# A change to a kernel

A Trainium2 kernel in raw Bass. Each change is traced through the code before it is run; then its result is given, and at the end why.

## The inputs

The reference program's inputs, by name, type and shape:

~~~text
x: float32 [8, 256, 256]
ctx_1024: float32 [8, 120, 256]
L0_xattn_Wq: float32 [256, 512]
L0_xattn_Wkv: float32 [256, 1024]
L0_xattn_null_kv: float32 [2, 64]
L0_xattn_ln_q_g: float32 [512]
L0_xattn_ln_q_b: float32 [512]
L0_xattn_ln_out_g: float32 [512]
L0_xattn_ln_out_b: float32 [512]
L0_xattn_Wout: float32 [512, 256]
L0_ffn_norm_weight: float32 [256]
L0_ffn_router_w: float32 [8, 256]
L0_ffn_router_b: float32 [8]
L0_ffn_fc1_w: float32 [8, 1024, 256]
L0_ffn_fc1_b: float32 [8, 1024]
L0_ffn_fc2_w: float32 [8, 256, 1024]
L0_ffn_fc2_b: float32 [8, 256]
~~~

## The kernel

This version passes the check below. Parts that the changes do not touch are left out, as marked.

~~~python
from contextlib import ExitStack
import concourse.bass as bass
from concourse import mybir
ALU = mybir.AluOpType
ACT = mybir.ActivationFunctionType
AX = mybir.AxisListType
F32 = mybir.dt.float32
F32R = mybir.dt.float32r
BF16 = mybir.dt.bfloat16
I32 = mybir.dt.int32
U32 = mybir.dt.uint32
P = 128
EPS = 1e-5
TOP_BIT = 30
FAR = 999.0
def steps(eng, n, stages, extra={}):
    lag = max(l for l, _ in stages)
    head = lag + 2
    pairs = (n - max(0, *(-l for l, _ in stages)) - head) // 2
    assert all(i < head or i >= head + 2 * max(pairs, 0) for i in extra)
    def step(i):
        for l, stage in stages:
            if 0 <= i - l < n:
                stage(i - l, (i - l) % 2, (i - l) // 2)
        if i in extra:
            extra[i]()
    for i in range(head):
        step(i)
    if pairs > 1:
        with eng.Fori(0, pairs) as j:
            for h in range(2):
                for l, stage in stages:
                    first = head + h - l
                    stage(2 * j + first, first % 2, j + first // 2)
    else:
        pairs = 0
    for i in range(head + 2 * pairs, n + lag):
        step(i)
def at_least(eng, sem, value):
    if isinstance(value, int) and value <= 0:
        return
    eng.wait_ge(sem, value)
def wait_apart(eng, sem, value, passes):
    at_least(eng, sem, value)
    if not isinstance(value, int):
        eng.sem_inc(passes)
def xattn_experts(nc, a, out, xn_dram):
    NB, NX, H = 8, 256, 256
    M = a["ctxT"].shape[-1]
    M1 = M + 1
    INNER = a["wq"].shape[-1]
    HEADS, HD = 8, INNER // 8
    C = INNER // P
    KH = H // P
    T = NB * NX
    NT = T // P
    E = a["w1T"].shape[0]
    FF = a["w1T"].shape[-1]
    FC = FF // P
    CAP = T // E
    CS = CAP // P
    ET = E * NT
    AHEAD = 3
    assert ET == P and CS == 2
    ctx = ExitStack()
    with ctx:
        def sb(name, shape, dt=F32):
            return ctx.enter_context(nc.sbuf_tensor(name, shape, dt))
        attention = ExitStack()
        def sba(name, shape, dt=F32):
            return attention.enter_context(nc.sbuf_tensor(name, shape, dt))
        def pb(name):
            return ctx.enter_context(nc.psum_tensor(name, [P, 512], F32))
        def sem(name):
            return ctx.enter_context(nc.semaphore(name))
        def sem2(name):
            return [sem(name + "_even"), sem(name + "_odd")]
# ... lines 78 to 135 left out
        w1 = sb("w1", [P, KH, FF])
        w2 = sb("w2", [P, FC, H])
        w1_hi = sb("w1_hi", [P, 2, KH, FF], F32R)
        w1_lo = sb("w1_lo", [P, 2, KH, FF], F32R)
        w2_hi = sb("w2_hi", [P, 2, FC, H], F32R)
        w2_lo = sb("w2_lo", [P, 2, FC, H], F32R)
        wk = sba("wk", [P, KH, INNER])
        wv = sba("wv", [P, KH, INNER])
        wq = sba("wq", [P, KH, INNER])
        wo = sba("wo", [P, C, H])
        bow = sba("bow", [P, C, P])
        gq = sba("gq", [P, INNER])
        bq = sba("bq", [P, INNER])
        wqsum = sba("wqsum", [P, KH])
        wqmean = sba("wqmean", [P, KH])
        cT = sba("cT", [P, 2 + AHEAD, KH, M])
        nkmax0 = sba("nkmax0", [P, 2, C])
        nkmax = sba("nkmax", [P, 2, C])
        nulld = sba("nulld", [P, 2, C])
        kexp = sba("kexp", [P, 2, C, M1])
        ksum = sba("ksum", [P, 2, C])
        krec = sba("krec", [P, 2, C])
        keT = sba("keT", [M1, INNER])
        vs = sba("vs", [M1, 2, INNER])
        kv = sba("kv", [P, NB, C, P])
        xT = sba("xT", [P, 2, KH, P])
        xs = sba("xs", [P, 2, H])
        xr = sba("xr", [P, 2, H])
        statx = sba("statx", [P, 2, 6])
        squares = sba("squares", [P, 2, INNER], BF16)
        sumsq = sba("sumsq", [P, 2, 1])
        stato = sba("stato", [P, 2, 6])
        mvx = sba("mvx", [P, 2, 2])
# ... lines 169 to 192 left out
        bank = [pb(f"bank{i}") for i in range(8)]
        s_wk = sem("s_wk")
        s_wv = sem("s_wv")
# ... lines 196 to 199 left out
        s_mean = sem("s_mean")
        s_wqsum = sem("s_wqsum")
        s_wqc = sem("s_wqc")
        s_const = sem("s_const")
        s_ctx = sem2("s_ctx")
        s_ctx_first = [sem(f"s_ctx_first{b}") for b in range(AHEAD)]
        s_k = sem("s_k")
        s_v = sem("s_v")
        s_kneg = sem("s_kneg")
        s_kexp = sem("s_kexp")
        s_vs = sem("s_vs")
        s_keT = sem("s_keT")
        s_keTs = sem("s_keTs")
        s_ctxkv = sem("s_ctxkv")
        s_ksum = sem("s_ksum")
        s_kv = sem("s_kv")
        s_x = sem2("s_x")
        s_xr = sem2("s_xr")
        s_eps = sem("s_eps")
        s_sq = sem("s_sq")
        s_var = sem("s_var")
        s_q = sem("s_q")
        s_rq = sem("s_rq")
        s_u = sem("s_u")
# ... lines 224 to 272 left out
        s_hml = sem("s_hml")
        s_y = sem("s_y")
        s_yb = sem("s_yb")
        s_ys = sem("s_ys")
        s_sc = sem2("s_sc")
        s_pass_dve, s_pass_pool, s_pass_sp = sem("s_pass_dve"), sem("s_pass_pool"), sem("s_pass_sp")
        def ctx_of(b, p):
            return cT[:, 2 + b if isinstance(b, int) and b < AHEAD else p]
        G = FC // 2
        def quarter(w, p, j):
            w = w[:] if p is None else w[:, p]
            rows, cols = w.shape[1], w.shape[2]
            if rows == KH:
                return w[:, j // 2, (j % 2) * (cols // 2):(j % 2 + 1) * (cols // 2)]
            return w[:, 2 * j:2 * j + 2, :]
        def bcast(ap, n):
            return ap.rearrange("(a n) -> a n", a=1).to_broadcast([P, n])
        PREP_BIAS = 1 + C
        PREP_MEAN = PREP_BIAS + KH + 1
        PREP_GAIN = PREP_MEAN + C
        PREP_DONE = PREP_GAIN + 1 + KH + C
        CONSTS = 9
        SM_PROB = 5
        ROUNDS = TOP_BIT // 2
        masks = bank[4][:, :].bitcast(BF16)
        SEL_RANKS, SEL_DONE = 2, 14
        def bit_counted(k):
            return 2 + 6 * k + 3
        BIT_MASKS = bit_counted(ROUNDS - 1) + 5
# ... lines 302 to 308 left out
        def _(sp):
            def ctx_load(b):
                if b >= AHEAD + 2:
                    sp.wait_ge(s_v, b - 1)
                into = ctx_of(b, b % 2)
                sp.dma_start(into, a["ctxT"][b]).then_inc(s_ctx_first[b] if b < AHEAD else s_ctx[b % 2], 16)
            def w_load(e, p, r):
                wait_apart(sp, s_w1l, 4 * e, s_pass_sp)
                sp.dma_start(w1[:], a["w1T"][e]).then_inc(s_w1, 16)
                wait_apart(sp, s_w2l, 4 * e, s_pass_sp)
                sp.dma_start(w2[:], a["w2T"][e]).then_inc(s_w2, 16)
            def x_load(t, p, r):
                wait_apart(sp, s_eps, 3 * (t - 1), s_pass_sp)
                wait_apart(sp, s_q, t - 1, s_pass_sp)
                sp.dma_start(xT[:, p], a["xT"][r][:, :, p * P:(p + 1) * P]).then_inc(s_x[p], 16)
                sp.dma_start(xs[:, p], a["x"][r][p * P:(p + 1) * P, :]).then_inc(s_x[p], 16)
            ctx_load(0)
            sp.dma_start(wk[:], a["wk"]).then_inc(s_wk, 16)
            sp.dma_start(nullk[:], a["nullk"]).then_inc(s_wk, 16)
            sp.dma_start(ident, a["ident"]).then_inc(s_ident, 16)
            sp.dma_start(wv[:], a["wv"]).then_inc(s_wv, 16)
            for p in range(2):
                sp.dma_start(vs[M:M1, p, :], a["nullv"]).then_inc(s_wv, 16)
            ctx_load(1)
            ctx_load(2)
            for dst, src in middle:
                sp.dma_start(dst, src).then_inc(s_mid, 16)
            for b in range(3, AHEAD + 2):
                ctx_load(b)
            for t in range(2):
                x_load(t, t, 0)
            for dst, src in late:
                sp.dma_start(dst, src).then_inc(s_late, 16)
            for b in range(AHEAD + 2, NB):
                ctx_load(b)
            w_load(0, 0, 0)
            def xr_load(t, p, r):
                wait_apart(sp, s_x1, t - 1, s_pass_sp)
                sp.dma_start(xr[:, p], a["x"][r][p * P:(p + 1) * P, :]).then_inc(s_xr[p], 16)
            def x1_store(t, p, r):
                wait_apart(sp, s_x1, t + 1, s_pass_sp)
                sp.dma_start(out[r][p * P:(p + 1) * P, :], x1[:, p]).then_inc(s_x1st[p], 16)
            def xn_store(t, p, r):
                wait_apart(sp, s_xn, t + 1, s_pass_sp)
                sp.dma_start(xn_dram[r][p * P:(p + 1) * P, :], xn[:, p]).then_inc(s_xnst[p], 16)
            steps(sp, NT, [(0, lambda t, p, r: None if isinstance(t, int) and t < 2 else x_load(t, p, r)),
                           (5, xr_load), (7, x1_store), (8, xn_store)])
            steps(sp, E - 1, [(0, lambda e, p, r: w_load(e + 1, 1 - p, r + p))])
        @block.tensor
        def _(pe):
            K, V, TK, CKV = bank[0], bank[1], bank[2], bank[3]
            mean_q, mean_o, bias_o = bank[4], bank[5], bank[6]
            def k_and_v(b, p, r):
                if isinstance(b, int) and b == 0:
                    pe.wait_ge(s_wk, 32)
                if isinstance(b, int) and b < AHEAD:
                    pe.wait_ge(s_ctx_first[b], 16)
                else:
                    pe.wait_ge(s_ctx[p], 16 * (r - 1 + p))
                at_least(pe, s_kexp, b)
                for c in range(C):
                    for k in range(KH):
                        mm = pe.matmul(K[:, c * M:(c + 1) * M], wk[:, k, c * P:(c + 1) * P], ctx_of(b, p)[:, k, :],
                                       start=(k == 0), stop=(k == KH - 1))
                mm.then_inc(s_k, 1)
                if isinstance(b, int) and b == 0:
                    pe.wait_ge(s_wv, 48)
                at_least(pe, s_vs, b)
                for k in range(KH):
                    mm = pe.matmul(V[0:M, :], ctx_of(b, p)[:, k, :], wv[:, k, :], start=(k == 0),
                                   stop=(k == KH - 1))
                mm.then_inc(s_v, 1)
            def k_turn(b, p, r):
                if isinstance(b, int) and b == 0:
                    pe.wait_ge(s_ident, 16)
                pe.wait_ge(s_kexp, b + 1)
                at_least(pe, s_keTs, b)
                for c in range(C):
                    mm = pe.transpose(TK[0:M1, c * P:(c + 1) * P], kexp[:, p, c, :], ident)
                mm.then_inc(s_keT, 1)
            def k_times_v(b, p, r):
                pe.wait_ge(s_keTs, b + 1)
                pe.wait_ge(s_vs, b + 1)
                at_least(pe, s_kv, b)
                for c in range(C):
                    mm = pe.matmul(CKV[:, c * P:(c + 1) * P], keT[:, c * P:(c + 1) * P],
                                   vs[:, p, c * P:(c + 1) * P], start=True, stop=True)
                mm.then_inc(s_ctxkv, 1)
            def query_mean():
                pe.wait_ge(s_mid, 16 * len(middle))
                for k in range(KH):
                    mm = pe.matmul(mean_q[:, 0:INNER], ones, wq[:, k, :], start=(k == 0), stop=(k == KH - 1))
                mm.then_inc(s_mean, 1)
            def bias_row():
                pe.wait_ge(s_prep, PREP_BIAS)
                for c in range(C):
                    mm = pe.matmul(bias_o[:, 0:H], bow[:, c, :], wo[:, c, :], start=(c == 0), stop=(c == C - 1))
                mm.then_inc(s_mean, 1)
            def output_mean():
                pe.wait_ge(s_prep, PREP_GAIN)
                for c in range(C):
                    mm = pe.matmul(mean_o[:, 0:H], ones, wo[:, c, :], start=(c == 0), stop=(c == C - 1))
                mm.then_inc(s_mean, 1)
            steps(pe, NB, [(1, k_turn), (0, k_and_v), (1, k_times_v)],
                  {1: query_mean, 2: bias_row, NB: output_mean})
            Q, O = bank[0:2], bank[2:4]
            TQ, TO, W, X = bank[4:8]
            def queries(t, p, r):
                pe.wait_ge(s_x[p], 32 * (r + 1))
                at_least(pe, s_u, t - 1)
                for k in range(KH):
                    mm = pe.matmul(Q[p][:, :], xT[:, p, k, :], wq[:, k, :], start=(k == 0), stop=(k == KH - 1))
                mm.then_inc(s_q, 1)
            def q_turn(t, p, r):
                pe.wait_ge(s_qe, t + 1)
                at_least(pe, s_qTs, t)
                for c in range(C):
                    mm = pe.transpose(TQ[:, c * P:(c + 1) * P], zq[:, p, c * P:(c + 1) * P], ident)
                mm.then_inc(s_qT, 1)
            def attend(t, p, r):
                pe.wait_ge(s_qTs, t + 1)
                if isinstance(t, int) and t < 2:
                    pe.wait_ge(s_kv, NB)
                at_least(pe, s_os, t - 1)
                for c in range(C):
                    mm = pe.matmul(O[p][:, c * P:(c + 1) * P], qT[:, c * P:(c + 1) * P], kv[:, r, c, :],
                                   start=True, stop=True)
                mm.then_inc(s_o, 1)
            def o_turn(t, p, r):
                pe.wait_ge(s_os, t + 1)
                at_least(pe, s_oTs, t)
                for c in range(C):
                    mm = pe.transpose(TO[:, c * P:(c + 1) * P], os_[:, p, c * P:(c + 1) * P], ident)
                mm.then_inc(s_oT, 1)
            def project(t, p, r):
                if isinstance(t, int) and t == 0:
                    pe.wait_ge(s_prep, PREP_DONE)
                pe.wait_ge(s_oTs, t + 1)
                at_least(pe, s_x1, t)
                for c in range(C):
                    mm = pe.matmul(W[:, 0:H], oT[:, c * P:(c + 1) * P], wo[:, c, :],
                                   start=(c == 0), stop=(c == C - 1))
                mm.then_inc(s_w, 1)
            def xn_turn(t, p, r):
                pe.wait_ge(s_xn, t + 1)
                at_least(pe, s_logit, t)
                for k in range(KH):
                    mm = pe.transpose(X[:, k * P:(k + 1) * P], xn[:, p, k * P:(k + 1) * P], ident)
                mm.then_inc(s_xnT, 1)
            def route(t, p, r):
                pe.wait_ge(s_xnTs, t + 1)
                for k in range(KH):
                    mm = pe.matmul(X[:, H:H + E], xnT[:, k * P:(k + 1) * P], rw[:, k, :],
                                   start=(k == 0), stop=(k == KH - 1))
                mm.then_inc(s_lg, 1)
            pe.wait_ge(s_kexp, NB)
            pe.wait_ge(s_vs, NB)
            pe.wait_ge(s_wqc, KH)
            steps(pe, NT, [(4, o_turn), (0, queries), (7, xn_turn), (3, attend), (2, q_turn), (7, route),
                           (4, project)])
            SEL = bank[0]
# ... lines 470 to 484 left out
            LIST, XE = bank[0], bank[1]
            HB, Y = bank[2:6], bank[6:8]
            def lists(e, p, r):
                pe.wait_ge(s_oh, (NT + 1) * (e + 1))
                at_least(pe, s_idx, 4 * e)
                for s in range(CS):
                    for t in range(NT):
                        mm = pe.matmul(LIST[:, 5 * s:5 * s + 5], onehot[:, t, s * P:(s + 1) * P],
                                       fields[:, t, :],
                                       start=(t == 0), stop=(t == NT - 1))
                mm.then_inc(s_il, 1)
            def xe_turn(e, p, r):
                pe.wait_ge(s_xe[p], 32 * (r + 1))
                at_least(pe, s_xes, KH * e)
                for s in range(CS):
                    for k in range(KH):
                        mm = pe.transpose(XE[:, k * CAP + s * P:k * CAP + (s + 1) * P],
                                          xe[:, p, s, k * P:(k + 1) * P], ident)
                mm.then_inc(s_xeT, 1)
# ... lines 504 to 533 left out
            stages += [(1, lambda e, p, r, g=g: second(g, e, p)) for g in range(G // 2)]
            stages += [(0, xe_turn)]
            stages += [(1, lambda e, p, r, g=g: second(g, e, p)) for g in range(G // 2, G)]
            steps(pe, E, stages)
        @block.vector
        def _(dve):
            K, CKV = bank[0], bank[3]
            mean_q, mean_o, bias_o = bank[4], bank[5], bank[6]
            dve.wait_ge(s_wk, 32)
            dve.tensor_scalar(nnullk[:], nullk[:], -1.0, None, ALU.mult).then_inc(s_prep, 1)
            dve.wait_ge(s_prep, 1)
            def bias_operands():
                dve.wait_ge(s_mid, 16 * len(middle))
                for c in range(C):
                    dve.tensor_scalar(bow[:, c, :], ones, bo[:, c:c + 1], float(NX), ALU.mult, ALU.mult)\
                       .then_inc(s_prep, 1)
            def centre_queries():
                dve.wait_ge(s_mean, 1)
                for k in range(KH):
                    dve.tensor_tensor(wq[:, k, :], wq[:, k, :], mean_q[:, 0:INNER], ALU.subtract)\
                       .then_inc(s_prep, 1)
            def gain_output():
                dve.wait_ge(s_wqsum, 1 + KH)
                dve.tensor_scalar(wqmean[:], wqsum[:], -1.0 / INNER, None, ALU.mult).then_inc(s_prep, 1)
                dve.wait_ge(s_mean, 2)
                for c in range(C):
                    dve.tensor_scalar(wo[:, c, :], wo[:, c, :], go[:, c:c + 1], None, ALU.mult)\
                       .then_inc(s_prep, 1)
            def centre_output():
                dve.tensor_copy(bout[:], bias_o[:, 0:H]).then_inc(s_prep, 1)
                for k in range(KH):
                    dve.tensor_scalar(rw[:, k, :], rw[:, k, :], nw[:, k:k + 1], None, ALU.mult)\
                       .then_inc(s_prep, 1)
                dve.wait_ge(s_mean, 3)
                for c in range(C):
                    dve.scalar_tensor_tensor(out=wo[:, c, :], in0=mean_o[:, 0:H], scalar=-float(NX) / INNER,
                                             in1=wo[:, c, :], op0=ALU.mult, op1=ALU.add).then_inc(s_prep, 1)
            def k_max(b, p, r):
                dve.wait_ge(s_k, b + 1)
                at_least(dve, s_kexp, b - 1)
                dve.tensor_reduce(nkmax0[:, p, :], K[:, 0:C * M].rearrange("q (c m) -> q c m", c=C), AX.X,
                                  ALU.max, negate=True).then_inc(s_kneg, 1)
                dve.wait_ge(s_kneg, 3 * b + 1)
                dve.tensor_tensor(nkmax[:, p, :], nkmax0[:, p, :], nnullk[:], ALU.min).then_inc(s_kneg, 1)
                dve.wait_ge(s_kneg, 3 * b + 2)
                dve.tensor_tensor(nulld[:, p, :], nkmax[:, p, :], nullk[:], ALU.add).then_inc(s_kneg, 1)
            def kv_scale(b, p, r):
                if isinstance(b, int) and b == 0:
                    dve.wait_ge(s_const, CONSTS)
                dve.wait_ge(s_kexp, b + 1)
                dve.tensor_tensor(ksum[:, p, :], ksum[:, p, :], kexp[:, p, :, M], ALU.add).then_inc(s_ksum, 1)
                dve.wait_ge(s_ksum, 2 * b + 1)
                dve.reciprocal(krec[:, p, :], ksum[:, p, :]).then_inc(s_ksum, 1)
# ... lines 587 to 590 left out
                    ins = dve.scalar_tensor_tensor(
                        out=kv[part, b, :, part],
                        in0=CKV[part, :].rearrange("q (c d) -> q c d", c=C)[:, :, part], scalar=8.0,
                        in1=krec[part, p, :].unsqueeze(2).to_broadcast([HD, C, HD]),
                        op0=ALU.mult, op1=ALU.mult)
                ins.then_inc(s_kv, 1)
            steps(dve, NB, [(0, k_max), (1, kv_scale)],
                  {1: bias_operands, 2: centre_queries, NB - 1: gain_output, NB: centre_output})
            Q, O = bank[0:2], bank[2:4]
            W, X = bank[6:8]
            heads = "q (h d) -> q h d"
            def x_stats(t, p, r):
                dve.wait_ge(s_x[p], 32 * (r + 1))
                dve.bn_stats(statx[:, p, :], xs[:, p, :]).then_inc(s_eps, 1)
            def x_aggr(t, p, r):
                wait_apart(dve, s_eps, 3 * t + 1, s_pass_dve)
                dve.bn_aggr(mvx[:, p, :], statx[:, p, :]).then_inc(s_eps, 1)
            def x_eps(t, p, r):
                dve.wait_ge(s_eps, 3 * t + 2)
                dve.tensor_scalar(epsx[:, p, :], mvx[:, p, 1:2], EPS, EPS, ALU.add, ALU.mult).then_inc(s_eps, 1)
            def q_var(t, p, r):
                dve.wait_ge(s_sq, t + 1)
                dve.wait_ge(s_eps, 3 * t + 3)
                at_least(dve, s_rq, t - 1)
                dve.scalar_tensor_tensor(out=varq[:, p, :], in0=sumsq[:, p, :], scalar=1.0 / INNER,
                                         in1=epsx[:, p, :], op0=ALU.mult, op1=ALU.add).then_inc(s_var, 1)
            def q_norm(t, p, r):
                dve.wait_ge(s_rq, t + 1)
                at_least(dve, s_qT, t - 1)
                dve.scalar_tensor_tensor(out=zq[:, p, :], in0=Q[p][:, :], scalar=rq[:, p, :], in1=gq[:],
                                         op0=ALU.mult, op1=ALU.mult).then_inc(s_u, 1)
            def q_max(t, p, r):
                dve.wait_ge(s_zb, t + 1)
                at_least(dve, s_qe, t - 1)
                dve.tensor_reduce(nqmax[:, p, :], zq[:, p, :].rearrange(heads, d=HD), AX.X, ALU.max, negate=True)\
                   .then_inc(s_qmax, 1)
            def q_rec(t, p, r):
                dve.wait_ge(s_qe, t + 1)
                dve.reciprocal(qrec[:, p, :], qsum[:, p, :]).then_inc(s_qrec, 1)
            def o_scale(t, p, r):
                dve.wait_ge(s_o, t + 1)
                dve.wait_ge(s_qrec, t + 1)
                at_least(dve, s_oT, t - 1)
                at_least(dve, s_ro, t - 1)
                dve.tensor_tensor(os_[:, p, :].rearrange(heads, d=HD), O[p][:, :].rearrange(heads, d=HD),
                                  qrec[:, p, :].unsqueeze(2).to_broadcast([P, HEADS, HD]), ALU.mult)\
                   .then_inc(s_os, 1)
            def o_stats(t, p, r):
                dve.wait_ge(s_os, t + 1)
                dve.bn_stats(stato[:, p, :], os_[:, p, :]).then_inc(s_ostat, 1)
            def o_aggr(t, p, r):
                wait_apart(dve, s_ostat, 3 * t + 1, s_pass_dve)
                dve.bn_aggr(mvo[:, p, :], stato[:, p, :]).then_inc(s_ostat, 1)
            def o_var(t, p, r):
                dve.wait_ge(s_ostat, 3 * t + 2)
                dve.tensor_scalar(varo[:, p, :], mvo[:, p, 1:2], EPS, None, ALU.add).then_inc(s_ostat, 1)
            def residual(t, p, r):
                dve.wait_ge(s_w, t + 1)
                dve.wait_ge(s_ro, t + 1)
                dve.wait_ge(s_xb, t + 1)
                at_least(dve, s_r1, 2 * (t - 1))
                at_least(dve, s_xn, t - 1)
                at_least(dve, s_x1st[p], 16 * r)
                dve.scalar_tensor_tensor(out=x1[:, p, :], in0=W[:, 0:H], scalar=ro[:, p, :], in1=xr[:, p, :],
                                         op0=ALU.mult, op1=ALU.add).then_inc(s_x1, 1)
            def x1_stats(t, p, r):
                dve.wait_ge(s_x1, t + 1)
                dve.bn_stats(stat1[:, p, :], x1[:, p, :]).then_inc(s_x1stat, 1)
            def x1_aggr(t, p, r):
                wait_apart(dve, s_x1stat, 3 * t + 1, s_pass_dve)
                dve.bn_aggr(mv1[:, p, :], stat1[:, p, :]).then_inc(s_x1stat, 1)
            def x1_var(t, p, r):
                dve.wait_ge(s_x1stat, 3 * t + 2)
                dve.tensor_scalar(var1[:, p, :], mv1[:, p, 1:2], 1.0 + EPS, EPS * EPS, ALU.mult, ALU.add)\
                   .then_inc(s_x1stat, 1)
            def take_logits(t, p, r):
                dve.wait_ge(s_lg, t + 1)
                dve.tensor_tensor(logit[:, :, t], X[:, H:H + E],
                                  rb[:], ALU.add).then_inc(s_logit, 1)
# ... lines 670 to 727 left out
            def one_hots(e, tiles):
                at_least(dve, s_il, e)
                for t in tiles:
                    dve.tensor_scalar(onehot[:, t, :], slotsb[:], slot[:, bass.ds(e * NT + t, 1)], None,
                                      ALU.is_equal).then_inc(s_oh, 1)
            def take_fields(e, p, r):
                at_least(dve, s_il, e)
                dve.tensor_copy(fields[:], list5[:, bass.ds(e * NT, NT), :]).then_inc(s_oh, 1)
# ... lines 736 to 764 left out
            LIST, XE, Y = bank[0], bank[1], bank[6:8]
            def take_lists(e, p, r):
                dve.wait_ge(s_il, e + 1)
                at_least(dve, s_ys, CS * (e - 1))
                dve.tensor_copy(listed[:, p, :, :], LIST[:, 0:5 * CS].rearrange("q (s f) -> q s f", f=5))\
                   .then_inc(s_idx, 1)
                dve.wait_ge(s_idx, 4 * e + 1)
                dve.tensor_tensor(idx[:, p, :], listed[:, p, :, 0], listed[:, p, :, 1], ALU.add).then_inc(s_idx, 1)
                dve.tensor_tensor(ghm[:, p, :], listed[:, p, :, 2], listed[:, p, :, 3], ALU.add).then_inc(s_idx, 1)
                dve.wait_ge(s_idx, 4 * e + 3)
                dve.tensor_tensor(ge[:, p, :], ghm[:, p, :], listed[:, p, :, 4], ALU.add).then_inc(s_idx, 1)
            def xe_low(e, p, r):
                dve.wait_ge(s_xeh, e + 1)
                for k in range(KH):
                    dve.scalar_tensor_tensor(out=xeT_lo[:, k, :], in0=XE[:, k * CAP:(k + 1) * CAP],
                                             scalar=nw[:, k:k + 1], in1=xeT_hi[:, k, :].bitcast(F32),
                                             op0=ALU.mult, op1=ALU.subtract).then_inc(s_xes, 1)
            def split_hm(e, g):
                dve.wait_ge(s_hmh, G * e + g + 1)
                dve.tensor_tensor(hm_lo[:, 2 * g:2 * g + 2, :], hm[:, 2 * g:2 * g + 2, :],
                                  hm_hi[:, 2 * g:2 * g + 2, :].bitcast(F32), ALU.subtract).then_inc(s_hml, 1)
            def w1_low(e, p, r):
                if isinstance(e, int) and e < 2:
                    return
                for j in range(4):
                    dve.wait_ge(s_w1h, 4 * e + j + 1)
                    dve.tensor_tensor(quarter(w1_lo, p, j), quarter(w1, None, j),
                                      quarter(w1_hi, p, j).bitcast(F32), ALU.subtract).then_inc(s_w1l, 1)
            def add_bias(s, e, p, r):
                dve.wait_ge(s_y, CS * e + s + 1)
                if s == 0:
                    at_least(dve, s_ys, CS * (e - 1))
                    at_least(dve, s_sc[p], 32 * r)
                    dve.tensor_copy(idx_back[:, p, :], idx[:, p, :]).then_inc(s_back, 1)
                dve.tensor_tensor(yb[:, p, s, :], Y[s][:, 0:H], b2[:, e, :], ALU.add).then_inc(s_yb, 1)
# ... lines 800 to 805 left out
                       (1, lambda e, p, r: add_bias(1, e, p, r))]
            dve.wait_ge(s_sel, SEL_DONE)
            take_fields(0, 0, 0)
            steps(dve, E, stages)
        @block.scalar
        def _(act):
            K, V, TK = bank[0], bank[1], bank[2]
            def k_exp(b, p, r):
                act.wait_ge(s_kneg, 3 * (b + 1))
                at_least(act, s_keT, b - 1)
                at_least(act, s_ksum, 2 * (b - 1))
                for c in range(C):
                    act.activation(kexp[:, p, c, 0:M], K[:, c * M:(c + 1) * M], ACT.Exp,
                                   bias=nkmax[:, p, c:c + 1], accum_out=ksum[:, p, c:c + 1])
                act.activation(kexp[:, p, :, M], nulld[:, p, :], ACT.Exp).then_inc(s_kexp, 1)
            def v_copy(b, p, r):
                act.wait_ge(s_v, b + 1)
                at_least(act, s_ctxkv, b - 1)
                act.activation(vs[0:M, p, :], V[0:M, :], ACT.Copy).then_inc(s_vs, 1)
            def keT_copy(b, p, r):
                act.wait_ge(s_keT, b + 1)
                at_least(act, s_ctxkv, b)
                act.activation(keT[:], TK[0:M1, :], ACT.Copy).then_inc(s_keTs, 1)
            def sum_query_rows():
                act.wait_ge(s_prep, PREP_BIAS + KH)
                for k in range(KH):
                    act.activation(squares[:, k, :], wq[:, k, :], ACT.Copy, accum_out=wqsum[:, k:k + 1])\
                       .then_inc(s_wqsum, 1)
            def centre_query_rows():
                act.wait_ge(s_prep, PREP_MEAN)
                for k in range(KH):
                    act.activation(wq[:, k, :], wq[:, k, :], ACT.Identity, bias=wqmean[:, k:k + 1])\
                       .then_inc(s_wqc, 1)
            act.wait_ge(s_const, 1)
            act.activation(warm[:], mhalf[:, 0:1], ACT.Exp).then_inc(s_wqsum, 1)
            steps(act, NB, [(1, keT_copy), (0, k_exp), (0, v_copy)],
                  {2: sum_query_rows, NB: centre_query_rows})
            Q = bank[0:2]
            TQ, TO, W, X = bank[4:8]
            def q_squares(t, p, r):
                act.wait_ge(s_q, t + 1)
                at_least(act, s_var, t - 1)
                act.activation(squares[:, p, :], Q[p][:, :], ACT.Square, accum_out=sumsq[:, p, :]).then_inc(s_sq, 1)
            def q_exp(t, p, r):
                act.wait_ge(s_qmax, t + 1)
                at_least(act, s_qrec, t - 1)
                for h in range(HEADS):
                    part = zq[:, p, h * HD:(h + 1) * HD]
                    ins = act.activation(part, part, ACT.Exp, bias=nqmax[:, p, h:h + 1],
                                         accum_out=qsum[:, p, h:h + 1])
                ins.then_inc(s_qe, 1)
            def qT_copy(t, p, r):
                act.wait_ge(s_qT, t + 1)
                at_least(act, s_o, t)
                act.activation(qT[:], TQ[:, :], ACT.Copy).then_inc(s_qTs, 1)
            def oT_copy(t, p, r):
                act.wait_ge(s_oT, t + 1)
                at_least(act, s_w, t)
                act.activation(oT[:], TO[:, :], ACT.Copy).then_inc(s_oTs, 1)
            def xn_scale(t, p, r):
                act.wait_ge(s_r1, 2 * (t + 1))
                act.wait_ge(s_x1, t + 1)
                at_least(act, s_xnT, t - 1)
                at_least(act, s_xnst[p], 16 * r)
                act.activation(xn[:, p, :], x1[:, p, :], ACT.Identity, bias=nm1[:, p, :], scale=r1[:, p, :]).then_inc(s_xn, 1)
            def xnT_copy(t, p, r):
                act.wait_ge(s_xnT, t + 1)
                at_least(act, s_lg, t)
                act.activation(xnT[:], X[:, 0:H], ACT.Copy).then_inc(s_xnTs, 1)
            steps(act, NT, [(2, q_exp), (4, oT_copy), (7, xnT_copy), (0, q_squares), (6, xn_scale),
                            (2, qT_copy)])
            act.wait_ge(s_sm, 2)
            act.activation(prob[:], logit[:], ACT.Exp).then_inc(s_lexp, 1)
            def w1_high(e, p, r):
                for j in range(4):
                    if j == 0:
                        act.wait_ge(s_w1, 16 * (e + 1))
                        at_least(act, s_h, G * (e - 1))
                    act.activation(quarter(w1_hi, p, j), quarter(w1, None, j), ACT.Copy).then_inc(s_w1h, 1)
            def w2_high(e, p, r):
                for j in range(4):
                    if j == 0:
                        act.wait_ge(s_w2, 16 * (e + 1))
                        at_least(act, s_y, CS * (e - 1))
                    act.activation(quarter(w2_hi, p, j), quarter(w2, None, j), ACT.Copy).then_inc(s_w2h, 1)
            for e in range(2):
                w1_high(e, e, 0)
                w2_high(e, e, 0)
            XE, HB = bank[1], bank[2:6]
            def xe_high(e, p, r):
                act.wait_ge(s_xeT, e + 1)
                at_least(act, s_h, G * e)
                for k in range(KH):
                    ins = act.activation(xeT_hi[:, k, :], XE[:, k * CAP:(k + 1) * CAP], ACT.Copy,
                                         scale=nw[:, k:k + 1])
                ins.then_inc(s_xeh, 1)
            def gelu(e, g):
                act.wait_ge(s_h, G * e + g + 1)
                at_least(act, s_hml, G * (e - 1) + g + 1)
                for f in range(2 * g, 2 * g + 2):
                    ins = act.activation(hm[:, f, :], HB[g % 4][:, (f % 2) * CAP:(f % 2 + 1) * CAP], ACT.Gelu,
                                         bias=b1[:, bass.ds(e, 1), f])
                ins.then_inc(s_hm, 1)
            def hm_high(e, g):
                act.wait_ge(s_hm, G * e + g + 1)
                if g == 0:
                    at_least(act, s_y, CS * e)
                act.activation(hm_hi[:, 2 * g:2 * g + 2, :], hm[:, 2 * g:2 * g + 2, :], ACT.Copy)\
                   .then_inc(s_hmh, 1)
            def weigh(e, p, r):
                for s in range(CS):
                    act.wait_ge(s_yb, CS * e + s + 1)
                    if s == 0:
                        at_least(act, s_sc[p], 32 * r)
                    act.activation(ys[:, p, s, :], yb[:, p, s, :], ACT.Copy, scale=ge[:, p, s:s + 1])\
                       .then_inc(s_ys, 1)
            def later(split):
                return lambda e, p, r: None if isinstance(e, int) and e < 2 else split(e, p, r)
# ... lines 924 to 928 left out
            steps(act, E, stages)
        @block.gpsimd
        def _(pool):
            pool.memset(mhalf[:], -0.5).then_inc(s_const, 1)
            pool.memset(count[:, 0:1], float(P)).then_inc(s_const, 1)
            pool.memset(kv[:], 0.0).then_inc(s_const, 1)
            pool.wait_ge(s_mid, 16 * len(middle))
            for i in range(4):
                pool.tensor_copy(constb[:, i, :], const[:, i, :]).then_inc(s_const, 1)
            pool.tensor_copy(slotsb[:], slots[:]).then_inc(s_const, 1)
            pool.tensor_copy(list5[:, :, 0:2], tokid[:]).then_inc(s_const, 1)
            def q_root(t, p, r):
                pool.wait_ge(s_var, t + 1)
                at_least(pool, s_u, t - 1)
                pool.tensor_tensor(rq[:, p, :], varq[:, p, :], mhalf[:, 0:1], ALU.pow).then_inc(s_rq, 1)
            def q_bias(t, p, r):
                pool.wait_ge(s_u, t + 1)
                pool.tensor_tensor(zq[:, p, :], zq[:, p, :], bq[:], ALU.add).then_inc(s_zb, 1)
            def o_root(t, p, r):
                pool.wait_ge(s_ostat, 3 * (t + 1))
                at_least(pool, s_x1, t - 1)
                pool.tensor_tensor(ro[:, p, :], varo[:, p, :], mhalf[:, 0:1], ALU.pow).then_inc(s_ro, 1)
            def x_bias(t, p, r):
                pool.wait_ge(s_xr[p], 16 * (r + 1))
                pool.tensor_tensor(xr[:, p, :], xr[:, p, :], bout[:], ALU.add).then_inc(s_xb, 1)
            def x1_root(t, p, r):
                pool.wait_ge(s_x1stat, 3 * (t + 1))
                at_least(pool, s_xn, t - 1)
                pool.tensor_tensor(r1[:, p, :], var1[:, p, :], mhalf[:, 0:1], ALU.pow).then_inc(s_r1, 1)
                wait_apart(pool, s_r1, 2 * t + 1, s_pass_pool)
                pool.tensor_scalar(nm1[:, p, :], mv1[:, p, 0:1], r1[:, p, :], -1.0, ALU.mult, ALU.mult)\
                    .then_inc(s_r1, 1)
# ... lines 961 to 966 left out
            def gather(e, p, r):
                at_least(pool, s_xeT, e - 1)
                wait_apart(pool, s_idx, 4 * (e + 1), s_pass_pool)
                for s in range(CS):
                    pool.indirect_dma_start(
                        xe[:, p, s, :], None, xn_rows,
                        bass.IndirectOffsetOnAxis(ap=idx[:, p, s:s + 1].bitcast(U32), axis=0)).then_inc(s_xe[p], 16)
            def scatter(e, p, r):
                if p == 0:
                    at_least(pool, s_sc[1], 32 * r)
                else:
                    pool.wait_ge(s_sc[0], 32 * (r + 1))
                wait_apart(pool, s_back, e + 1, s_pass_pool)
                wait_apart(pool, s_ys, CS * (e + 1), s_pass_pool)
                for s in range(CS):
                    pool.indirect_dma_start(
                        out_rows, bass.IndirectOffsetOnAxis(ap=idx_back[:, p, s:s + 1].bitcast(U32), axis=0),
                        ys[:, p, s, :], None, compute_op=ALU.add).then_inc(s_sc[p], 16)
            def w1_low(e, p, j):
                pool.wait_ge(s_w1h, 4 * e + j + 1)
                pool.tensor_tensor(quarter(w1_lo, p, j), quarter(w1, None, j), quarter(w1_hi, p, j).bitcast(F32),
                                   ALU.subtract).then_inc(s_w1l, 1)
            def w2_low(e, p, r):
                for j in range(4):
                    pool.wait_ge(s_w2h, 4 * e + j + 1)
                    pool.tensor_tensor(quarter(w2_lo, p, j), quarter(w2, None, j),
                                       quarter(w2_hi, p, j).bitcast(F32), ALU.subtract).then_inc(s_w2l, 1)
# ... lines 994 to 1004 left out
def build(nc, args, out):
    xn_dram = nc.dram_tensor("xn_rows", (8, 256, 256), F32, kind="Internal").ap()
    xattn_experts(nc, args, out, xn_dram)
def kernel(**inputs):
# ... lines 1009 to 1022 left out
    def rows(w):
        return w.reshape(-1, 128, w.shape[-1]).transpose(1, 0, 2)
    named = {
# ... lines 1026 to 1031 left out
        "nullk": _np.tile(i["L0_xattn_null_kv"][0], 2)[:, None].repeat(4, 1),
        "nullv": _np.tile(i["L0_xattn_null_kv"][1], 8)[None, :],
# ... lines 1034 to 1053 left out
    for name, value in named.items():
        value = _np.ascontiguousarray(value)
        arrays[f"in_{name}_dram"] = value
        args[name] = nc.dram_tensor(f"in_{name}_dram", value.shape, _mybir.dt.from_np(value.dtype),
                                    kind="ExternalInput").ap()
    out = nc.dram_tensor("out_0_dram", (8, 256, 256), F32, kind="ExternalOutput").ap()
# ... lines 1060 to 1063 left out
~~~

## The check

Each version is built for the chip and then run in the instruction-level simulator with its race detector on. The run must end, and the outputs must be finite and agree with the reference within bounds. A version can fail by a data race, a semaphore race, a deadlock, NaN or inf, wrong values, a read of memory that it has not written, or a refusal by the build. The simulator fills memory that was never written with NaN and refuses most reads of bytes that still belong to an earlier tile.

## Change 1, to the kernel above

~~~diff
--- before.py
+++ after.py
@@ -61,7 +61,8 @@
     CS = CAP // P
     ET = E * NT
     AHEAD = 3
-    assert ET == P and CS == 2
+    WHOLE = 2
+    assert ET == P and CS == 2 and FF == 2 * INNER
     ctx = ExitStack()
     with ctx:
         def sb(name, shape, dt=F32):
@@ -139,6 +140,8 @@
         w1_lo = sb("w1_lo", [P, 2, KH, FF], F32R)
         w2_hi = sb("w2_hi", [P, 2, FC, H], F32R)
         w2_lo = sb("w2_lo", [P, 2, FC, H], F32R)
+        wk_hi, wv_hi = w1_hi[:, 0, :, 0:INNER], w1_hi[:, 0, :, INNER:2 * INNER]
+        wk_lo, wv_lo = w1_lo[:, 0, :, 0:INNER], w1_lo[:, 0, :, INNER:2 * INNER]
         wk = sba("wk", [P, KH, INNER])
         wv = sba("wv", [P, KH, INNER])
         wq = sba("wq", [P, KH, INNER])
@@ -149,6 +152,8 @@
         wqsum = sba("wqsum", [P, KH])
         wqmean = sba("wqmean", [P, KH])
         cT = sba("cT", [P, 2 + AHEAD, KH, M])
+        cT_hi = sba("cT_hi", [P, 2, KH, M], F32R)
+        cT_lo = sba("cT_lo", [P, 2, KH, M], F32R)
         nkmax0 = sba("nkmax0", [P, 2, C])
         nkmax = sba("nkmax", [P, 2, C])
         nulld = sba("nulld", [P, 2, C])
@@ -158,8 +163,8 @@
         keT = sba("keT", [M1, INNER])
         vs = sba("vs", [M1, 2, INNER])
         kv = sba("kv", [P, NB, C, P])
-        xT = sba("xT", [P, 2, KH, P])
-        xs = sba("xs", [P, 2, H])
+        xT = sba("xT", [P, 4, KH, P])
+        xs = sba("xs", [P, 4, H])
         xr = sba("xr", [P, 2, H])
         statx = sba("statx", [P, 2, 6])
         squares = sba("squares", [P, 2, INNER], BF16)
@@ -203,6 +208,10 @@
         s_const = sem("s_const")
         s_ctx = sem2("s_ctx")
         s_ctx_first = [sem(f"s_ctx_first{b}") for b in range(AHEAD)]
+        s_wkvh = sem("s_wkvh")
+        s_wkvl = sem("s_wkvl")
+        s_ch = sem("s_ch")
+        s_cl = sem("s_cl")
         s_k = sem("s_k")
         s_v = sem("s_v")
         s_kneg = sem("s_kneg")
@@ -214,6 +223,7 @@
         s_ksum = sem("s_ksum")
         s_kv = sem("s_kv")
         s_x = sem2("s_x")
+        s_x_first = [sem(f"s_x_first{t}") for t in range(2)]
         s_xr = sem2("s_xr")
         s_eps = sem("s_eps")
         s_sq = sem("s_sq")
@@ -276,6 +286,13 @@
         s_ys = sem("s_ys")
         s_sc = sem2("s_sc")
         s_pass_dve, s_pass_pool, s_pass_sp = sem("s_pass_dve"), sem("s_pass_pool"), sem("s_pass_sp")
+        def x_of(x, t, p):
+            return x[:, 2 + t if isinstance(t, int) and t < 2 else p]
+        def x_loaded(eng, t, p, r):
+            if isinstance(t, int) and t < 2:
+                eng.wait_ge(s_x_first[t], 32)
+            else:
+                eng.wait_ge(s_x[p], 32 * r)
         def ctx_of(b, p):
             return cT[:, 2 + b if isinstance(b, int) and b < AHEAD else p]
         G = FC // 2
@@ -318,10 +335,12 @@
                 wait_apart(sp, s_w2l, 4 * e, s_pass_sp)
                 sp.dma_start(w2[:], a["w2T"][e]).then_inc(s_w2, 16)
             def x_load(t, p, r):
-                wait_apart(sp, s_eps, 3 * (t - 1), s_pass_sp)
-                wait_apart(sp, s_q, t - 1, s_pass_sp)
-                sp.dma_start(xT[:, p], a["xT"][r][:, :, p * P:(p + 1) * P]).then_inc(s_x[p], 16)
-                sp.dma_start(xs[:, p], a["x"][r][p * P:(p + 1) * P, :]).then_inc(s_x[p], 16)
+                if not (isinstance(t, int) and t < 4):
+                    wait_apart(sp, s_eps, 3 * (t - 1), s_pass_sp)
+                    wait_apart(sp, s_q, t - 1, s_pass_sp)
+                signal = s_x_first[t] if isinstance(t, int) and t < 2 else s_x[p]
+                sp.dma_start(x_of(xT, t, p), a["xT"][r][:, :, p * P:(p + 1) * P]).then_inc(signal, 16)
+                sp.dma_start(x_of(xs, t, p), a["x"][r][p * P:(p + 1) * P, :]).then_inc(signal, 16)
             ctx_load(0)
             sp.dma_start(wk[:], a["wk"]).then_inc(s_wk, 16)
             sp.dma_start(nullk[:], a["nullk"]).then_inc(s_wk, 16)
@@ -335,8 +354,8 @@
                 sp.dma_start(dst, src).then_inc(s_mid, 16)
             for b in range(3, AHEAD + 2):
                 ctx_load(b)
-            for t in range(2):
-                x_load(t, t, 0)
+            for t in range(4):
+                x_load(t, t % 2, t // 2)
             for dst, src in late:
                 sp.dma_start(dst, src).then_inc(s_late, 16)
             for b in range(AHEAD + 2, NB):
@@ -351,32 +370,50 @@
             def xn_store(t, p, r):
                 wait_apart(sp, s_xn, t + 1, s_pass_sp)
                 sp.dma_start(xn_dram[r][p * P:(p + 1) * P, :], xn[:, p]).then_inc(s_xnst[p], 16)
-            steps(sp, NT, [(0, lambda t, p, r: None if isinstance(t, int) and t < 2 else x_load(t, p, r)),
+            steps(sp, NT, [(0, lambda t, p, r: None if isinstance(t, int) and t < 4 else x_load(t, p, r)),
                            (5, xr_load), (7, x1_store), (8, xn_store)])
             steps(sp, E - 1, [(0, lambda e, p, r: w_load(e + 1, 1 - p, r + p))])
         @block.tensor
         def _(pe):
-            K, V, TK, CKV = bank[0], bank[1], bank[2], bank[3]
+            K, V, TK, CKV = (bank[0], bank[7]), bank[1], bank[2], bank[3]
             mean_q, mean_o, bias_o = bank[4], bank[5], bank[6]
-            def k_and_v(b, p, r):
-                if isinstance(b, int) and b == 0:
-                    pe.wait_ge(s_wk, 32)
-                if isinstance(b, int) and b < AHEAD:
+            def keys(b, p, r):
+                at_least(pe, s_kexp, b - 1)
+                if isinstance(b, int) and b < WHOLE:
+                    if b == 0:
+                        pe.wait_ge(s_wk, 32)
                     pe.wait_ge(s_ctx_first[b], 16)
-                else:
-                    pe.wait_ge(s_ctx[p], 16 * (r - 1 + p))
-                at_least(pe, s_kexp, b)
-                for c in range(C):
+                    for c in range(C):
+                        for k in range(KH):
+                            mm = pe.matmul(K[p][:, c * M:(c + 1) * M], wk[:, k, c * P:(c + 1) * P], cT[:, 2 + b, k, :],
+                                           start=(k == 0), stop=(k == KH - 1))
+                    mm.then_inc(s_k, 1)
+                    return
+                if isinstance(b, int) and b == WHOLE:
+                    pe.wait_ge(s_wkvl, 2)
+                pe.wait_ge(s_cl, b - WHOLE + 1)
+                for c in range(C):
+                    into, col = K[p][:, c * M:(c + 1) * M], slice(c * P, (c + 1) * P)
                     for k in range(KH):
-                        mm = pe.matmul(K[:, c * M:(c + 1) * M], wk[:, k, c * P:(c + 1) * P], ctx_of(b, p)[:, k, :],
-                                       start=(k == 0), stop=(k == KH - 1))
+                        pe.matmul(into, wk_hi[:, k, col], cT_lo[:, p, k, :], start=(k == 0), stop=False)
+                        pe.matmul(into, wk_hi[:, k, col], cT_hi[:, p, k, :], start=False, stop=False)
+                        mm = pe.matmul(into, wk_lo[:, k, col], cT_hi[:, p, k, :], start=False, stop=(k == KH - 1))
                 mm.then_inc(s_k, 1)
-                if isinstance(b, int) and b == 0:
-                    pe.wait_ge(s_wv, 48)
+            def values(b, p, r):
                 at_least(pe, s_vs, b)
+                if isinstance(b, int) and b < WHOLE:
+                    if b == 0:
+                        pe.wait_ge(s_wv, 48)
+                    for k in range(KH):
+                        mm = pe.matmul(V[0:M, :], cT[:, 2 + b, k, :], wv[:, k, :], start=(k == 0), stop=(k == KH - 1))
+                    mm.then_inc(s_v, 1)
+                    return
+                if isinstance(b, int) and b == WHOLE:
+                    pe.wait_ge(s_wkvl, 4)
                 for k in range(KH):
-                    mm = pe.matmul(V[0:M, :], ctx_of(b, p)[:, k, :], wv[:, k, :], start=(k == 0),
-                                   stop=(k == KH - 1))
+                    pe.matmul(V[0:M, :], cT_hi[:, p, k, :], wv_lo[:, k, :], start=(k == 0), stop=False)
+                    pe.matmul(V[0:M, :], cT_hi[:, p, k, :], wv_hi[:, k, :], start=False, stop=False)
+                    mm = pe.matmul(V[0:M, :], cT_lo[:, p, k, :], wv_hi[:, k, :], start=False, stop=(k == KH - 1))
                 mm.then_inc(s_v, 1)
             def k_turn(b, p, r):
                 if isinstance(b, int) and b == 0:
@@ -409,15 +446,15 @@
                 for c in range(C):
                     mm = pe.matmul(mean_o[:, 0:H], ones, wo[:, c, :], start=(c == 0), stop=(c == C - 1))
                 mm.then_inc(s_mean, 1)
-            steps(pe, NB, [(1, k_turn), (0, k_and_v), (1, k_times_v)],
+            steps(pe, NB, [(0, keys), (1, k_turn), (0, values), (1, k_times_v)],
                   {1: query_mean, 2: bias_row, NB: output_mean})
             Q, O = bank[0:2], bank[2:4]
             TQ, TO, W, X = bank[4:8]
             def queries(t, p, r):
-                pe.wait_ge(s_x[p], 32 * (r + 1))
+                x_loaded(pe, t, p, r)
                 at_least(pe, s_u, t - 1)
                 for k in range(KH):
-                    mm = pe.matmul(Q[p][:, :], xT[:, p, k, :], wq[:, k, :], start=(k == 0), stop=(k == KH - 1))
+                    mm = pe.matmul(Q[p][:, :], x_of(xT, t, p)[:, k, :], wq[:, k, :], start=(k == 0), stop=(k == KH - 1))
                 mm.then_inc(s_q, 1)
             def q_turn(t, p, r):
                 pe.wait_ge(s_qe, t + 1)
@@ -537,7 +574,7 @@
             steps(pe, E, stages)
         @block.vector
         def _(dve):
-            K, CKV = bank[0], bank[3]
+            K, CKV = (bank[0], bank[7]), bank[3]
             mean_q, mean_o, bias_o = bank[4], bank[5], bank[6]
             dve.wait_ge(s_wk, 32)
             dve.tensor_scalar(nnullk[:], nullk[:], -1.0, None, ALU.mult).then_inc(s_prep, 1)
@@ -571,7 +608,7 @@
             def k_max(b, p, r):
                 dve.wait_ge(s_k, b + 1)
                 at_least(dve, s_kexp, b - 1)
-                dve.tensor_reduce(nkmax0[:, p, :], K[:, 0:C * M].rearrange("q (c m) -> q c m", c=C), AX.X,
+                dve.tensor_reduce(nkmax0[:, p, :], K[p][:, 0:C * M].rearrange("q (c m) -> q c m", c=C), AX.X,
                                   ALU.max, negate=True).then_inc(s_kneg, 1)
                 dve.wait_ge(s_kneg, 3 * b + 1)
                 dve.tensor_tensor(nkmax[:, p, :], nkmax0[:, p, :], nnullk[:], ALU.min).then_inc(s_kneg, 1)
@@ -594,14 +631,26 @@
                         in1=krec[part, p, :].unsqueeze(2).to_broadcast([HD, C, HD]),
                         op0=ALU.mult, op1=ALU.mult)
                 ins.then_inc(s_kv, 1)
-            steps(dve, NB, [(0, k_max), (1, kv_scale)],
+            def ctx_split(b, p, r):
+                if isinstance(b, int) and b < WHOLE:
+                    return
+                if isinstance(b, int) and b < AHEAD:
+                    dve.wait_ge(s_ctx_first[b], 16)
+                else:
+                    dve.wait_ge(s_ctx[p], 16 * (r - 1 + p))
+                if not (isinstance(b, int) and b < WHOLE + 2):
+                    dve.wait_ge(s_v, b - 1)
+                dve.tensor_copy(cT_hi[:, p], ctx_of(b, p)).then_inc(s_ch, 1)
+                dve.wait_ge(s_ch, b - WHOLE + 1)
+                dve.tensor_tensor(cT_lo[:, p], ctx_of(b, p), cT_hi[:, p].bitcast(F32), ALU.subtract).then_inc(s_cl, 1)
+            steps(dve, NB, [(0, k_max), (-1, ctx_split), (1, kv_scale)],
                   {1: bias_operands, 2: centre_queries, NB - 1: gain_output, NB: centre_output})
             Q, O = bank[0:2], bank[2:4]
             W, X = bank[6:8]
             heads = "q (h d) -> q h d"
             def x_stats(t, p, r):
-                dve.wait_ge(s_x[p], 32 * (r + 1))
-                dve.bn_stats(statx[:, p, :], xs[:, p, :]).then_inc(s_eps, 1)
+                x_loaded(dve, t, p, r)
+                dve.bn_stats(statx[:, p, :], x_of(xs, t, p)).then_inc(s_eps, 1)
             def x_aggr(t, p, r):
                 wait_apart(dve, s_eps, 3 * t + 1, s_pass_dve)
                 dve.bn_aggr(mvx[:, p, :], statx[:, p, :]).then_inc(s_eps, 1)
@@ -809,13 +858,13 @@
             steps(dve, E, stages)
         @block.scalar
         def _(act):
-            K, V, TK = bank[0], bank[1], bank[2]
+            K, V, TK = (bank[0], bank[7]), bank[1], bank[2]
             def k_exp(b, p, r):
                 act.wait_ge(s_kneg, 3 * (b + 1))
                 at_least(act, s_keT, b - 1)
                 at_least(act, s_ksum, 2 * (b - 1))
                 for c in range(C):
-                    act.activation(kexp[:, p, c, 0:M], K[:, c * M:(c + 1) * M], ACT.Exp,
+                    act.activation(kexp[:, p, c, 0:M], K[p][:, c * M:(c + 1) * M], ACT.Exp,
                                    bias=nkmax[:, p, c:c + 1], accum_out=ksum[:, p, c:c + 1])
                 act.activation(kexp[:, p, :, M], nulld[:, p, :], ACT.Exp).then_inc(s_kexp, 1)
             def v_copy(b, p, r):
@@ -838,6 +887,10 @@
                        .then_inc(s_wqc, 1)
             act.wait_ge(s_const, 1)
             act.activation(warm[:], mhalf[:, 0:1], ACT.Exp).then_inc(s_wqsum, 1)
+            for k, (w, hi) in enumerate(((wk, wk_hi), (wv, wv_hi))):
+                act.wait_ge(s_wk if k == 0 else s_wv, 32 if k == 0 else 48)
+                for h in range(KH):
+                    act.activation(hi[:, h, :], w[:, h, :], ACT.Copy).then_inc(s_wkvh, 1)
             steps(act, NB, [(1, keT_copy), (0, k_exp), (0, v_copy)],
                   {2: sum_query_rows, NB: centre_query_rows})
             Q = bank[0:2]
@@ -932,6 +985,11 @@
             pool.memset(mhalf[:], -0.5).then_inc(s_const, 1)
             pool.memset(count[:, 0:1], float(P)).then_inc(s_const, 1)
             pool.memset(kv[:], 0.0).then_inc(s_const, 1)
+            for k, (w, hi, lo) in enumerate(((wk, wk_hi, wk_lo), (wv, wv_hi, wv_lo))):
+                for h in range(KH):
+                    pool.wait_ge(s_wkvh, KH * k + h + 1)
+                    pool.tensor_tensor(lo[:, h, :], w[:, h, :], hi[:, h, :].bitcast(F32), ALU.subtract)\
+                        .then_inc(s_wkvl, 1)
             pool.wait_ge(s_mid, 16 * len(middle))
             for i in range(4):
                 pool.tensor_copy(constb[:, i, :], const[:, i, :]).then_inc(s_const, 1)
~~~

### Trace

1. The diff, hunk by hunk.
   - `WHOLE = 2`, plus an assert that `FF == 2 * INNER`.
   - `wk_hi, wv_hi, wk_lo, wv_lo` are views of slot 0 of `w1_hi` and `w1_lo`.
   - `cT_hi, cT_lo` are new, with two slots each. `xT` and `xs` go from 2 to 4 slots.
   - New semaphores: `s_wkvh, s_wkvl, s_ch, s_cl, s_x_first`.
   - New helpers: `x_of, x_loaded`.
   - SP: x tiles 0 to 3 load up front; tiles 0 and 1 signal `s_x_first`.
   - PE: `k_and_v` is split into `keys` and `values`; K alternates banks 0 and 7; stage order changes; `queries` uses the helpers.
   - DVE: `k_max` reads `K[p]`; `ctx_split` is added at lag -1; `x_stats` uses the helpers.
   - ACT: `k_exp` reads `K[p]`; four hi copies are added. Pool: four lo subtractions are added.

2. Shapes. `Q[p][:, :]` is a full 512-column bank fed by `wq[:, k, :]`, so INNER = 512 and C = 4. `quarter` takes four pairs of rows from `w2`, so FC = 8 and FF = 1024. The assert holds, and the views `[:, 0, :, 0:512]` and `[:, 0, :, 512:1024]` are in bounds and disjoint.

3. Space. `xT` and `xs` grow by 2048 bytes each. The two cT splits take 32·M bytes together, at most 4064 since M1 ≤ 128. The total cannot be formed because allocations are left out. The five expert weight pairs and buffers printed come to about 80 KiB and the printed attention tensors to several tens more, against about 208 KiB. No pressure is visible.

4. Aliased weights: who writes them? ACT does `act.wait_ge(s_wk if k == 0 else s_wv, 32 if k == 0 else 48)` and then copies. `s_wk` gets wk and nullk, 32; `s_wv` gets wv and two nullv, 48. Pool waits `KH * k + h + 1` = 1, 2, 3, 4 and increments `s_wkvl` to 4. PE waits 2 before keys(2) and 4 before values(2). Waiting on lo covers hi, because Pool read hi after ACT's signal.
   Can expert writes land while PE still reads? `w1_high(0, 0, 0)` runs on ACT after `act.wait_ge(s_sm, 2)` and after all its attention stages, including `v_copy(7)` and `k_exp(7)`, which follow values(7) and keys(7). The lo writer `w1_low` waits on `s_w1h`, which comes after those copies. No overlap.

5. Is the prelude circular? Pool's `mhalf` memset precedes its new waits, so ACT's `s_const` ≥ 1 is met. ACT then needs only DMAs that SP issues without a wait. Pool reaches CONSTS = 3+4+1+1 = 9 later than before, and kv_scale(0) waits for it. Nothing in ACT's prelude needs DVE, so this ends.

6. `steps` with a negative lag, on DVE: head 3, pairs = (8 − 1 − 3)//2 = 2, loop i = 3..6, tail i = 7, 8. Extras 1, 2, 7, 8 pass the assert. ctx_split gets b = i+1: i=0 gives 1 (returns), i=1 gives 2, i=2 gives 3 (both ints), the loop gives 4..7, and i=7 gives 8, skipped. Batch 0 is never visited and needs nothing. On PE, pairs = 2 and keys(2) is at i = 2 as an int, so both `b == WHOLE` branches are taken.

7. ctx_split waits. b=2: `s_ctx_first[2]`, slot cT[4]. b=3: p=1, r=1, `s_ctx[1]` ≥ 16. b=4: `s_ctx[0]` ≥ 16. b=5: `s_ctx[1]` ≥ 32. b=7: ≥ 48. These match the loads. Load 5 reuses cT[1] after `s_v` ≥ 4, i.e. values(3), which followed keys(3) and its wait `s_cl` ≥ 2, so ctx_split(3) had read the slot and passed its wait. That also stops load 5 from filling the count of load 3, the hazard the Trainium skill's DMA page describes for two DMAs in flight on one semaphore.

8. cT_hi and cT_lo reuse. b=4 waits `s_v` ≥ 3, so values(2) is done, and keys(2) before it in PE order. b=7 waits 6, covering values(5). Same-engine read after write is covered: `s_ch` ≥ b−1, with b=2 giving 1 and b=7 giving 6; `s_cl` for keys is the same count. All operands start at partition 0, so no DVE quadrant question arises.

9. K in two banks: is `at_least(pe, s_kexp, b - 1)` enough? keys(2) waits 1: k_exp(0) has read bank 0, and it waited for k_max(0). keys(7) waits 6: k_exp(5) has left bank 7. Bank 7 has no other printed user in this phase (mean_q 4, mean_o 5, bias_o 6). Later X = bank 7 is written after `pe.wait_ge(s_kexp, NB)`. Meanwhile PE writes one bank while DVE and ACT read the other, so the bank-by-quadrant collision rule on the Trainium skill's PSUM page is kept.

10. Did the weaker `s_kexp` wait protect anything else? nkmax slots: k_max(b) itself waits `s_kexp` ≥ b−1. kexp slots: k_exp waits `s_keT` ≥ b−1 and `s_ksum` ≥ 2(b−1). DVE may now raise `s_kneg` past 3(b+1) before ACT arrives, but one in-order engine makes every increment, so the threshold still marks the same one.

11. Deadlock at a middle trip, i = 5. keys(5) needs ctx_split(5) (DVE step 4) and k_exp(3). k_turn(4) needs k_exp(4). values(5) needs v_copy(4). k_times_v(4) needs keT_copy(4), first in ACT step 5, and kv_scale(3), DVE step 4. DVE step 5: k_max(5) needs keys(5); ctx_split(6) needs values(4), already issued in PE step 4; kv_scale(4) needs k_times_v(4), which does not depend on it. Load 6 needs values(4). Every edge points backwards. At i=7 ctx_split is absent; the extras keep their chain.

12. x tiles. Loads t=0, 1 go to slots 2, 3; t=2, 3 to slots 0, 1. Readers use `x_of` identically. In any `steps` call the loop starts at head − l ≥ 2, so t < 2 is always an int, even for the x_stats list that is left out. Counts: t=2 waits 32·1, t=4 waits 64, t=15 waits 32·7; each matches the loads after the first pair. Load 4 waits `s_eps` ≥ 9 and `s_q` ≥ 3, so tile 2 has been read and both its waits passed. SP skips t < 4 in `steps`, where head is 10.

13. Matmul groups. Each K column group has start on its first matmul and stop on its last; six in all. The next c clears bank bits only, and the earlier group is complete. Both operands are F32R, written by ACT Copy, DVE or Pool. The three products drop only lo·lo, so precision stays near fp32. Whether an unusual M would be refused in F32R, the Trainium skill does not say.

14. Weighing. The riskiest new access is the rewrite of the `cT_hi`/`cT_lo` slots under PE's reads, closed by `dve.wait_ge(s_v, b - 1)`. Next is keys(b) into a K bank, closed by `s_kexp` ≥ b−1. No printed line leads to a failure, so the version is expected to pass. The residue is the unprinted space total, the shifted overlap of expert tensors with attention space, and F32R operand rules.

Verdict before the run: it passes the check (chance of passing: 82 in 100).

### Result

The version passed the check.

## Why change 1 passed

A near version failed with a data race:

~~~text
PsumBankConflict: PSUM bank conflict (core 0): PE WRITE(bank0) and the earlier Activation READ(bank0) both use PSUM bank 0, partitions 0-31, and nothing orders them: the earlier instruction is Activation instruction #16 and engine PE is only synchronized with Activation instructions through #12.
Prior Instruction I-3694 : ACT Activation out=[dt.float32@kexp_set+847:[[968, 128], [1, 120]], dt.float32@ksum_set+7:[[8, 128], [1, 1]]] in=[dt.float32@bank0_set+360:[[512, 128], [1, 120]], dt.float32@nkmax_set+7:[[8, 128], [1, 1]], 1, 0] func=ActivationFunctionType.Exp 
[cut]
~~~

From that version to this one (the hunks that bear on the fault; 8 others are left out):

~~~diff
--- before.py
+++ after.py
@@ -849,5 +859,5 @@
         @block.scalar
         def _(act):
-            K, V, TK = bank[0], bank[1], bank[2]
+            K, V, TK = (bank[0], bank[7]), bank[1], bank[2]
             def k_exp(b, p, r):
                 act.wait_ge(s_kneg, 3 * (b + 1))
@@ -855,5 +865,5 @@
                 at_least(act, s_ksum, 2 * (b - 1))
                 for c in range(C):
-                    act.activation(kexp[:, p, c, 0:M], K[:, c * M:(c + 1) * M], ACT.Exp,
+                    act.activation(kexp[:, p, c, 0:M], K[p][:, c * M:(c + 1) * M], ACT.Exp,
                                    bias=nkmax[:, p, c:c + 1], accum_out=ksum[:, p, c:c + 1])
                 act.activation(kexp[:, p, :, M], nulld[:, p, :], ACT.Exp).then_inc(s_kexp, 1)
~~~

The easiest place to break is K's move to two banks. `keys` now waits only `at_least(pe, s_kexp, b - 1)`, so before writing batch 2 into bank 0, PE knows only that `k_exp(0)` is done. That suffices because every reader alternates too: ACT has `K, V, TK = (bank[0], bank[7]), bank[1], bank[2]` and reads `K[p][:, c * M:(c + 1) * M]`, so `k_exp(1)` reads bank 7.

The near version left ACT on `bank[0]` for all batches. Its message shows an Exp reading `bank0_set+360`, which is c = 3 with M = 120, and writing `kexp_set+847` = 484 + 363 and `ksum_set+7` = 4 + 3, so p = 1: an odd batch reading the even bank.

Counting ACT's activations from 1: the warm-up is 1, the four weight copies 2 to 5, `k_exp(0)` 6 to 10, `v_copy(0)` 11, `keT_copy(0)` 12, and the last Exp of `k_exp(1)` over the keys 16. These fit #12 and #16. The writer is likely `keys(2)`: `k_times_v(0)` had waited `s_keTs` ≥ 1, but nothing made PE wait for `k_exp(1)`. The rule, that a bank is rewritten only after an ordered end of its reads, is in the message and in the PSUM page of the Trainium skill.

On a chip. No chip run of this version is shown, and a pass in the simulator leaves that open.

The trace in hindsight. The forecast was right. Step 9 decided it: with K in banks 0 and 7, `s_kexp` ≥ b−1 covers the last reader of the bank about to be written. It relies on ACT's `K[p]`, which step 1 recorded. Step 14 ranked this second, behind the cT split slots.

Step 3 is false in "five expert weight pairs": the printed expert weights are six tensors, `w1`, `w2`, `w1_hi`, `w1_lo`, `w2_hi`, `w2_lo`, or three pairs. Their sum of 80 KiB is right. Steps 3 and 14 left space and the overlap of left-out allocations open, and step 13 left F32R at an unusual M open; the passing check settles these for build and simulator, with M = 120.

To carry over. When a PSUM operand is split over two banks and the writer's wait is loosened by one turn, check that the writer and every reader on each engine select the bank by the same parity. One reader left on the old bank loses its ordering.
